# A change to a kernel

A Trainium2 kernel in raw Bass. Each change is traced through the code before it is run; then its result is given, and at the end why.

## The inputs

The reference program's inputs, by name, type and shape:

~~~text
L0_attn_x: float32 [8, 1024, 128]
L0_attn_W_in: float32 [512, 128]
L0_attn_conv_w: float32 [256, 4]
L0_attn_conv_b: float32 [256]
L0_attn_W_x: float32 [96, 256]
L0_attn_W_dt: float32 [256, 64]
L0_attn_b_dt: float32 [256]
L0_attn_A_log: float32 [256, 16]
L0_attn_Dp: float32 [256]
L0_attn_W_out: float32 [128, 256]
L0_ffn_Wqkv: float32 [384, 128]
L0_ffn_bqkv: float32 [384]
L0_ffn_Wo: float32 [128, 128]
L0_ffn_bo: float32 [128]
L0_ffn_g1: float32 [128]
L0_ffn_be1: float32 [128]
L0_ffn_g2: float32 [128]
L0_ffn_be2: float32 [128]
L0_ffn_Wg: float32 [8, 128]
L0_ffn_W1: float32 [8, 128, 512]
L0_ffn_b1: float32 [8, 512]
L0_ffn_W2: float32 [8, 512, 128]
L0_ffn_b2: float32 [8, 128]
~~~

## The kernel

This version passes the check below. Parts that the changes do not touch are left out, as marked.

~~~python
from contextlib import ExitStack
import concourse.bass as bass
from concourse import mybir
ALU = mybir.AluOpType
ACT = mybir.ActivationFunctionType
AX = mybir.AxisListType
F32 = mybir.dt.float32
BF16 = mybir.dt.bfloat16
I32 = mybir.dt.int32
P = 128
SEQS, LENGTH, D = 8, 1024, 128
DI, NST, RANK, TAPS = 256, 16, 64, 4
HEADS, HD, EXPERTS, DF = 4, 32, 8, 512
EPS = 1e-5
LINEAR_FROM = 30.0
HALF = 512
STEPS = SEQS * LENGTH // HALF
CH = DI // P
TT = HALF // P
RING = 4
CM_RING = 8
GROUPS, GT = 16, 4
BLK = 32
BLKS = P // BLK
POS = BLK // SEQS
CAP = SEQS * LENGTH + P
ROW = 2 * D + 1
# ... lines 28 to 32 left out
def mamba(nc, sem, carrier, banks, pairs, sel, ident, half_neg, x, w_in_t, conv_rows, per_channel, w_x_t, w_dt_t, w_out_t, x1, c_rows, late_loads, s_late,
# ... lines 34 to 37 left out
    with ctx:
        ps_y, ps_bx = banks[0:2], banks[2:6]
        m1, m0 = banks[6:8]
# ... lines 41 to 60 left out
        xn = sb("xn", [P, TT, D])
# ... lines 62 to 64 left out
        sp = front["xT"].rearrange("p (c l) -> p c l", c=CH)
        def both(first, second):
            return [first.rearrange("p (a b) -> p a b", a=second.shape[1]), second[:, :, :]]
        xc = both(front["qT"], sb("xc", [P, CH, HALF]))
# ... lines 69 to 71 left out
        u = both(front["xn"], sb("u", [P, CH, HALF]))
# ... lines 73 to 76 left out
        hstate = sb("hstate", [P, (STEPS + SEQS) * NST * CH])
        abuf = sb("abuf", [P, RING, CH, HALF])
        at = 2 * 4 * ROW
        hbuf = arena[:, at:at + RING * CH * HALF].rearrange("p (r c l) -> p r c l", r=RING, c=CH)
        at += RING * CH * HALF
        crep = arena[:, at:at + RING * HALF].rearrange("p (r l) -> p r l", r=RING)
        cm = sb("cm", [P, CM_RING, CH, HALF])
        ygT = sb("ygT", [P, TT, DI])
        yg = sb("yg", [P, CH, HALF])
        tsq = sb("tsq", [P, TT])
# ... lines 87 to 92 stand in the diff
        s_w = sem("w_x_w_dt_loaded")
        s_wo = sem("w_out_loaded")
        s_ident = sem("ident_made")
# ... lines 96 to 115 left out
        s_dbc = sem("dbc_projected")
# ... lines 117 to 124 left out
        s_delta = sem("delta_ready")
        s_u = sem("u_ready")
# ... lines 127 to 135 left out
        s_save = sem("state_saved")
        s_cm = sem("cm_ready")
# ... lines 138 to 160 left out
        def made(g, n):
# ... lines 162 to 184 left out
        def _(sp_):
            def load(dst, src, done):
                sp_.dma_start(dst, src).then_inc(done, 16)
            def load_x(f):
                if past(f, 1):
                    sp_.wait_ge(s_xn, f)
                    sp_.sem_inc(carrier, 1)
                sp_.dma_start(xin[:, :, :], x_t[bass.ds(f, 1)].rearrange("o p t d -> (o p) t d")).then_inc(s_xin, 16)
            def load_residual(t):
                if past(t, 1):
                    sp_.wait_ge(s_x1, t)
                    sp_.sem_inc(carrier, 1)
                sp_.dma_start(xres[:, :, :], x_t[bass.ds(t, 1)].rearrange("o p t d -> (o p) t d")).then_inc(s_xres, 16)
            def store_x1(t):
                sp_.wait_ge(s_x1, t + 1)
                sp_.sem_inc(carrier, 1)
                sp_.dma_start(x1_t[bass.ds(t, 1)].rearrange("o p t d -> (o p) t d"), x1t[:, :, :]).then_inc(s_x1st, 16)
            def store_c(f):
                sp_.wait_ge(s_split, f + 1)
                sp_.sem_inc(carrier, 1)
                if past(f, 2):
                    sp_.wait_ge(s_cm, (f - 1) * NST)
                    sp_.sem_inc(carrier, 1)
                sp_.dma_start(c_rows[parity(f)], dbc[BROW + NST:P, :]).then_inc(s_crows, 16)
            def load_c(g, n):
                k = g * NST + n
                if n == 0:
                    sp_.wait_ge(s_crows, 16 * (g + 1))
                    sp_.sem_inc(carrier, 1)
                if past(k, RING):
                    sp_.wait_ge(s_cm, k - RING + 1)
# ... lines 216 to 221 stand in the diff
                    sp_.wait_ge(s_a, NST * (STEPS - 1))
                    sp_.sem_inc(carrier, 1)
                    sp_.wait_ge(s_u, STEPS - 1)
                    sp_.sem_inc(carrier, 1)
                    sp_.wait_ge(s_x1st, 16 * (STEPS // 2))
                    sp_.sem_inc(carrier, 1)
                    sp_.dma_start(front["xg"][:, j * TT * D:(j + 1) * TT * D], first_rows[j])\
                       .then_inc(S[f"xg_loaded{j}"], 16)
                if n == 4:
                    sp_.wait_ge(s_xc_mm, 2 * STEPS)
# ... lines 232 to 241 stand in the diff
                    if isinstance(g, int) and g == STEPS - 1:
                        ahead(n)
                    if n == (1 if past(g, 1) else 5) and has(g + 3):
                        load_x(g + 3)
                    if n == 3 and not past(g, 1):
                        for dst, src in late_loads:
                            sp_.dma_start(dst, src).then_inc(s_late, 16)
# ... lines 249 to 266 left out
            run_steps(step, sp_)
            store_x1(STEPS - 2)
            load_residual(STEPS - 1)
            sp_.wait_ge(S["v_copied"], 1)
# ... lines 271 to 276 stand in the diff
        def _(pe):
            def turn_x(f):
# ... lines 279 to 281 left out
                for t in range(TT):
                    mm = pe.transpose(bank_x(f)[:, t * P:(t + 1) * P], xn[:, t, :], ident[:, :])
# ... lines 284 to 342 left out
            def state_in(g, n):
# ... lines 344 to 361 left out
                for c in range(CH):
                    if past(k, 2):
                        pe.wait_ge(s_scan, 2 * (k - 2) + c + 1)
                    for j in range(TT):
                        dst = ps_bx[n % 2 * CH + c][:, j * P:(j + 1) * P]
# ... lines 367 to 383 left out
            def sum_state(g, n):
                pe.wait_ge(s_cm, g * NST + n + 1)
# ... lines 386 to 397 left out
            def t_project(t):
# ... lines 399 to 405 left out
                for j in range(TT):
                    for c in range(CH):
# ... lines 408 to 421 stand in the diff
                if n == 9:
                    pe.wait_ge(S["q_copied"], 1)
                    pe.matmul(m1[:, :], w["wqk"][:, D:2 * D], xT, start=True, stop=True).then_inc(S["k_projected"], 1)
                if n == 12:
                    pe.wait_ge(S["k_copied"], HEADS)
                    for i in range(TT):
                        mm = pe.matmul(m1[:, i * D:(i + 1) * D], front["xT"][:, i * P:(i + 1) * P],
                                       w["wqk"][:, 2 * D:3 * D], start=True, stop=True)
# ... lines 430 to 483 left out
            f_xc(1, 0, range(TAPS))
            f_xc(1, 1, (0, 1))
# ... lines 486 to 493 stand in the diff
        def _(act):
            def root(out, var, s_out, count):
                act.activation(out[:, :], var, ACT.Ln, bias=eps[:, 0:1]).then_inc(s_out, 1)
# ... lines 497 to 515 left out
            def f_xnT(f):
# ... lines 517 to 520 left out
                act.activation(xt[:, TAPS - 1:], bank_x(f)[:, :], ACT.Copy).then_inc(s_xnT, 1)
                act.wait_ge(s_halo, 2 * f)
                act.activation(xt[:, 0:TAPS - 1], halo[:, bass.ds(f, 1), :].rearrange("p o k -> p (o k)"),
                               ACT.Copy).then_inc(s_halo, 1)
# ... lines 525 to 527 left out
            def f_xc(f):
# ... lines 529 to 531 left out
                for c in range(CH):
                    act.wait_ge(s_xc_mm, 2 * f + 1 + c)
                    act.activation(xc[parity(f)][:, c, :], bank_xc(f, c)[:, :], ACT.Silu,
                                   bias=cb[:, c:c + 1]).then_inc(s_xc, 1)
# ... lines 536 to 587 left out
            def scaled(g, n):
# ... lines 589 to 591 left out
                if past(g, 1) or n >= 4:
                    act.wait_ge(s_bx, made(g, n - 4) + CH)
# ... lines 594 to 597 left out
            def t_copy(t):
# ... lines 599 to 601 left out
                act.activation(yg[:, :, :], y_pair[:, :, :], ACT.Copy).then_inc(s_yg, 1)
# ... lines 603 to 609 left out
            def norm_ahead(j):
                act.wait_ge(S["b_rstd"], 2 * j + 2)
                if j == 0:
                    act.wait_ge(s_bu, (STEPS - 1) * len(PRODUCT))
                    act.wait_ge(s_ut_mm, STEPS - 1)
                for i in range(TT):
                    c = (j * TT + i) * D
# ... lines 617 to 625 stand in the diff
                    act.activation(front["xT"][:, 0:HALF], m1[:, :], ACT.Copy).then_inc(S["xT_copied"], 1)
                if n == 8:
                    act.wait_ge(S["q_projected"], 1)
                    act.wait_ge(s_u, STEPS - 1)
                    act.wait_ge(s_dbc, STEPS - 1)
# ... lines 631 to 643 stand in the diff
                        ahead(n)
                    if n == 5 and has(g + 2):
# ... lines 646 to 693 left out
            act.activation(aneg[:, :, :], aneg[:, :, :], ACT.Copy, scale=-1.0).then_inc(s_aneg, 1)
            f_softplus(0)
            act.wait_ge(s_aneg, 1)
            decay(0, 0)
# ... lines 698 to 705 stand in the diff
        def _(dve):
            def norm_stats(src, st, mean_var, s_bn, count):
# ... lines 708 to 720 left out
            def f_delta(f):
                dve.wait_ge(s_spln, f + 1)
                if past(f, 2):
                    dve.wait_ge(s_a, (f - 1) * NST)
                    dve.wait_ge(s_u, f - 1)
                dve.scalar_tensor_tensor(out=delta[parity(f)][:, :, :], in0=sp[:, :, :], scalar=LINEAR_FROM,
                                         in1=m_pair[:, :, :], op0=ALU.min, op1=ALU.max).then_inc(s_delta, 1)
            def first_u():
                dve.wait_ge(s_delta, 1)
                dve.wait_ge(s_xc, 2)
                dve.tensor_tensor(u[0][:, :, :], delta[0][:, :, :], xc[0][:, :, :], ALU.mult).then_inc(s_u, 1)
            def scan(g, n):
                k = g * NST + n
                dve.wait_ge(s_a, k + 1)
                if past(k, RING):
                    dve.wait_ge(s_cm, k - RING + 1)
                    if n % 2 == 0:
                        dve.wait_ge(s_save, g * (NST // 2) + (n - RING) // 2 + 1)
# ... lines 739 to 754 left out
            def gate(t):
# ... lines 756 to 759 left out
                dve.tensor_tensor(ygT[:, :, :], y_pair[:, :, :].rearrange("p h (j d) -> p (h j) d", j=2),
                                  zsT[:, parity(t), :, :], ALU.mult).then_inc(s_gate, 1)
# ... lines 762 to 770 left out
            def stats_ahead(j):
                dve.wait_ge(S[f"xg_loaded{j}"], 16)
                if j == 1:
                    dve.wait_ge(S["b_rstd"], 2)
                norm_stats(lambda i: front["xg"][:, (j * TT + i) * D:(j * TT + i + 1) * D], front["stat"], front["mv"],
                           S["b_stats"], j)
                dve.wait_ge(S["b_stats"], 2 * j + 2)
                dve.tensor_scalar(front["vare"][:, :], front["mv"][:, :, 1], EPS, None, ALU.add)
                dve.tensor_scalar(front["nmean"][:, :], front["mv"][:, :, 0], -1.0, None, ALU.mult)\
                   .then_inc(S["b_variance"], 1)
            def v_ahead():
                dve.wait_ge(S["v_projected"], 1)
                dve.wait_ge(s_ub, (STEPS - 1) * (NST // 2))
                dve.wait_ge(s_bx, PE_MADE * (STEPS - 1))
                dve.tensor_tensor(front["vs"].rearrange("p (a i d) -> p a i d", a=2, i=TT)[:, 0],
                                  m1[:, :].rearrange("p (w d) -> p w d", w=TT),
                                  w["rows"][:, 0, :].unsqueeze(1).broadcast_to([P, TT, D]), ALU.add)\
                   .then_inc(S["v_copied"], 1)
# ... lines 789 to 794 stand in the diff
                        ahead(n)
                    if n >= 1:
# ... lines 797 to 811 left out
            def split_biases():
# ... lines 813 to 816 left out
                dve.tensor_scalar(first, first, 1.0 / D, None, ALU.mult).then_inc(bias_chain, 1)
# ... lines 818 to 837 left out
            dve.tensor_tensor(w_tap[:, :, :], cw_rows[:, :, :],
                              w_in[:, 0:DI].unsqueeze(1).broadcast_to([P, TAPS, DI]), ALU.mult).then_inc(s_taps, 1)
            f_stats(1)
            dve.wait_ge(s_wo, 32)
            dve.tensor_reduce(w_mean[:, :], w_out[:, :, :], AX.X, ALU.add).then_inc(s_wout, 1)
            dve.wait_ge(s_wout, 1)
            dve.tensor_scalar(w_mean[:, :], w_mean[:, :], 1.0 / D, None, ALU.mult).then_inc(s_wout, 1)
            dve.wait_ge(s_wout, 2)
            dve.tensor_tensor(w_out[:, :, :], w_out[:, :, :], w_mean[:, :].unsqueeze(2).broadcast_to([P, CH, D]),
                              ALU.subtract).then_inc(s_wout, 1)
            split_biases()
            f_delta(0)
# ... lines 850 to 857 stand in the diff
        def _(pool):
            def f_u(f):
                pool.wait_ge(s_delta, f + 1)
# ... lines 861 to 863 left out
                pool.tensor_tensor(u[parity(f)][:, :, :], delta[parity(f)][:, :, :], xc[parity(f)][:, :, :], ALU.mult).then_inc(s_u, 1)
# ... lines 865 to 875 left out
            def product(g, n):
# ... lines 877 to 882 left out
                pool.tensor_tensor(cm[:, n % CM_RING, :, :], hbuf[:, n % RING, :, :], c, ALU.mult).then_inc(s_cm, 1)
            def save(g, n):
                pool.tensor_copy(hstate[:, bass.ds((g + SEQS) * (NST * CH) + (n - 1) * CH, 2 * CH)],
                                 hbuf[:, (n - 1) % RING:n % RING + 1, :, HALF - 1].rearrange("p n c -> p (n c)"))\
                    .then_inc(s_save, 1)
            def select(part):
                pool.wait_ge(s_sel0, 2 + part)
# ... lines 890 to 892 left out
            def root_ahead(j):
                pool.wait_ge(S["b_variance"], j + 1)
                if j == 1:
                    pool.wait_ge(S["b_normed"], 1)
                pool.tensor_tensor(front["rstd"][:, :], front["vare"][:, :], half_neg[:, :], ALU.pow).then_inc(S["b_rstd"], 1)
                pool.wait_ge(S["b_rstd"], 2 * j + 1)
                pool.tensor_tensor(front["shift"][:, :], front["nmean"][:, :], front["rstd"][:, :], ALU.mult)\
                    .then_inc(S["b_rstd"], 1)
            def masks():
# ... lines 902 to 905 left out
                v = mask_l[:, :].rearrange("p (b m l) -> p b m l", m=POS, l=SEQS)
                pool.affine_select(out=v, in_=v, compare_op=ALU.not_equal, fill=1.0, base=0,
                                   pattern=[[0, BLKS], [-1, POS], [0, SEQS]], channel_multiplier=1)\
                    .then_inc(S["masks_made"], 1)
                v = mask_r[:, :, :].rearrange("p h (m l) -> p h m l", l=SEQS)
                pool.affine_select(out=v, in_=v, compare_op=ALU.not_equal, fill=0.0, base=0,
                                   pattern=[[0, GT * HEADS], [-1, POS], [0, SEQS]], channel_multiplier=1)\
                    .then_inc(S["masks_made"], 1)
# ... lines 914 to 919 stand in the diff
                        ahead(n)
                    if n + 4 in DIAGONAL:
# ... lines 922 to 934 left out
            pool.memset(ident[:, :], 0.0).then_inc(s_sel0, 1)
# ... lines 936 to 945 left out
                    diagonal(0, n)
            masks()
# ... lines 948 to 954 stand in the diff
EARLY_TILES = 28
EARLY_STEPS = 10
OVERLAP = 65
SCALE = HD ** -0.5
def attention(nc, sem, carrier, banks, pairs, sel, ident, half_neg, w, shared, x1, v_rows, routed, expert_loads, sb, arena, front, S):
    ps_s, ps_p, ps_to, ps_ot = banks[0:4]
    a1 = banks[4]
    a0, a2 = banks[6:8]
# ... lines 963 to 968 stand in the diff
    ones = sb("ones", [P, P], BF16)
    xg, xn = (front["xg"].rearrange("p (a i d) -> p a i d", a=2, i=GT),
# ... lines 971 to 976 stand in the diff
    vs = front["vs"].rearrange("p (a i d) -> p a i d", a=2, i=GT)
    vbd = halves[:, 2:4, 0:GT * BLKS * P].rearrange("p a (i b d) -> p a i b d", i=GT, b=BLKS)
    xb = sb("xb", [P, DEEP, GT, D])
    mx = sb("mx", [P, GT * HEADS])
    sub = sb("sub", [P, GT * HEADS, BLK])
    pr = sb("pr", [P, 2, GT, HEADS * BLK])
    pT = sb("pT", [P, GT, P])
    tot = sb("tot", [P, GT * HEADS])
# ... lines 985 to 1018 left out
    part_ = sb("part", [P, EXPERTS])
# ... lines 1020 to 1027 left out
    done = sb("tiles_done", [P, EXPERTS + 1])
    after = sb("place_after_done", [P, 1])
# ... lines 1030 to 1040 left out
    def wide(pair):
        return pair[:, :, 0:2 * WIDE].rearrange("p h (i d) -> p h i d", i=2)
    def later(s, q, made):
        return [j for j in due(s, q) if j >= made]
    def sync(sp):
        def load_x(j):
            if j >= 2:
                sp.wait_ge(S["b_normed"], j - 1)
# ... lines 1049 to 1066 left out
        def store_v(j):
            sp.wait_ge(S["v_copied"], j + 1)
            sp.sem_inc(carrier, 1)
            if j >= 2:
                sp.wait_ge(S[f"vbd_loaded{j % 2}"], 16 * HEADS * (j // 2))
                sp.sem_inc(carrier, 1)
            sp.dma_start(v_rows[j % 2].rearrange("(i p) d -> p i d", p=P), vs[:, j % 2, :, :]).then_inc(S["v_stored"], 16)
        def load_v(j):
# ... lines 1075 to 1081 stand in the diff
                sp.sem_inc(carrier, 1)
            for h in range(HEADS):
                sp.dma_start(vbd[h * BLK:(h + 1) * BLK, j % 2, :, :, h * HD:(h + 1) * HD].rearrange("k i j e -> k (i j) e"),
                             v_rows[j % 2].rearrange("(b k) d -> k b d", k=BLK)[:, :, h * HD:(h + 1) * HD])\
# ... lines 1086 to 1118 left out
    def tensor(pe):
        def turn_x(j):
            pe.wait_ge(S["b_normed"], j + 1)
            if j >= 2:
                pe.wait_ge(S["xn_by_pool"], j - 1)
            if j >= 1:
                pe.wait_ge(S["q_copied"], j)
            for i in range(GT):
                mm = pe.transpose(a0[:, i * P:(i + 1) * P], xn[:, j % 2, i, :], ident[:, :])
            mm.then_inc(S["b_transposed"], 1)
        def project_qk(j):
            pe.wait_ge(S["xT_copied"], j + 1)
            pe.matmul(a0[:, :], w["wqk"][:, 0:D], xT[:, :], start=True, stop=True).then_inc(S["q_projected"], 1)
            if j >= 1:
                pe.wait_ge(S["lx_ready"], j)
# ... lines 1134 to 1141 stand in the diff
            if j == 0:
                pe.wait_ge(S["masks_made"], 2)
# ... lines 1144 to 1148 left out
            pe.wait_ge(S["k_copied"], HEADS * (j + 1))
# ... lines 1150 to 1162 left out
        def sum_values(j):
            pe.wait_ge(S["pT_copied"], j + 1)
            pe.wait_ge(S[f"vbd_loaded{j % 2}"], 16 * HEADS * (j // 2 + 1))
# ... lines 1166 to 1170 left out
        def turn_o(j):
# ... lines 1172 to 1174 left out
            for i in range(GT):
                mm = pe.transpose(ps_ot[:, i * P:(i + 1) * P], o[:, i, :], ident[:, :])
            mm.then_inc(S["o_transposed"], 1)
        def project_o(j):
            pe.wait_ge(S["oT_copied"], j + 1)
            if j == 0:
                pe.wait_ge(S["w1_folded"], EXPERTS)
            pe.wait_ge(S["max_subtracted"], min(j + 3, GROUPS))
            if j >= 1:
                pe.wait_ge(S["lsum_ready"], j)
            for i in range(GT):
                mm = pe.matmul(wide(o_pair)[:, i // 2, i % 2, :], oT[:, i, :], w["wo"][:, :], start=True, stop=True)
            mm.then_inc(S["attn_projected"], 1)
        def ranks(j):
# ... lines 1189 to 1196 left out
            else:
                pe.wait_ge(S["masks_made"], 6)
                pe.wait_ge(S["w1_folded"], EXPERTS)
# ... lines 1200 to 1206 left out
        def fold_gate(part):
            if part == 0:
                pe.wait_ge(S["gap_chain"], 3)
                pe.matmul(a2[:, 0:EXPERTS], part_of_d[:, :].broadcast_to([P, P]), gate[:, :], start=True, stop=True)\
                  .then_inc(S["weights_summed"], 1)
# ... lines 1212 to 1219 left out
            for i in range(GT):
                mm = pe.matmul(wide(v_pair)[:, i // 2, i % 2, D:], xT[:, i * P:(i + 1) * P], centred,
                               start=True, stop=True)
            mm.then_inc(S["weights_summed"], 1)
        def fold_w1(e):
            if e == 0:
                pe.wait_ge(S["gap_chain"], 6)
                pe.wait_ge(S["w1_first_loaded"], 16)
# ... lines 1228 to 1235 stand in the diff
        def early_table(part):
            if part == 0:
                pe.wait_ge(S["carried"], 3 * EARLY_GROUPS)
                pe.matmul(a2[:, 2 * P:2 * P + EXPERTS], ones[:, :], cum_h[:, :], start=True, stop=True).then_inc(S["table_summed"], 1)
            elif part == 1:
                pe.wait_ge(S["early_chain"], 1)
                pe.matmul(a2[:, 2 * P:2 * P + EXPERTS], ones[:, :], more[:, :], start=True, stop=True)\
# ... lines 1243 to 1250 left out
        def late_table(part):
            if part == 0:
                pe.wait_ge(S["carried"], 3 * GROUPS)
                pe.matmul(a2[:, 0:EXPERTS], ones[:, :], cum_h[:, :], start=True, stop=True).then_inc(S["table_summed"], 1)
# ... lines 1255 to 1257 left out
            else:
                left = TILES - EARLY_TILES
                pe.wait_ge(S["table_chain"], TABLE_STEPS - 1)
                for i in range(2):
                    mm = pe.transpose(a2[0:1, i * P:i * P + left], cols[0:left, i:i + 1], ident[0:left, 0:left])
                mm.then_inc(S["table_summed"], 1)
# ... lines 1264 to 1271 stand in the diff
                sum_values(j)
            for j in due(s, 10):
                project_o(j)
            for j in due(s, 3):
                turn_probs(j)
            for j in later(s, -2, 1):
# ... lines 1278 to 1286 stand in the diff
            if s in (51, 52):
                early_table(s - 51)
# ... lines 1289 to 1295 left out
    def scalar(act):
        def b_norm(j):
            act.wait_ge(S["b_rstd"], roots(j + 1))
            if j >= 2:
                act.wait_ge(S["b_transposed"], j - 1)
                act.wait_ge(S["xb_ready"], j - 1)
            for i in range(POOL_TILES, GT):
                a = act.activation(xn[:, j % 2, i, :], xg[:, j % 2, i, :], ACT.Identity,
                                   bias=shift[:, i:i + 1], scale=rstd[:, i:i + 1])
            a.then_inc(S["b_normed"], 1)
        def root(out, var, s_out, before):
            act.activation(out[:, :], var, ACT.Ln, bias=eps1[:, 0:1]).then_inc(s_out, 1)
            act.wait_ge(s_out, before + 1)
            act.activation(out[:, :], out[:, :], ACT.Exp, scale=-0.5).then_inc(s_out, 1)
        def b_root(j):
            act.wait_ge(S["b_stats"], 2 * j + 2)
            act.wait_ge(S["gap_chain"], 3)
            act.wait_ge(S["b_normed"], j)
# ... lines 1314 to 1322 left out
        def norm1(j):
# ... lines 1324 to 1326 left out
            for i in range(GT):
                a = act.activation(pk[:, j % DEEP, i, 0:D], r1[:, j % 2, i, :], ACT.Identity, bias=shift1[:, i:i + 1],
                                   scale=rstd1[:, i:i + 1])
            a.then_inc(S["r1_normed"], 1)
        def copy_xT(j):
# ... lines 1332 to 1339 stand in the diff
            if j >= 2:
# ... lines 1341 to 1348 stand in the diff
                act.activation(kz[r, j % 2, :, h, :], a1[r, :].rearrange("p (w k) -> p w k", w=GT),
                               ACT.Identity, bias=w["bqk"][r, 1:2]).then_inc(S["k_copied"], 1)
        def exponent(j):
# ... lines 1352 to 1355 left out
            act.activation(pr[:, j % 2, :, :], sub[:, :, :].rearrange("p (i h) k -> p i (h k)", h=HEADS), ACT.Exp, scale=SCALE)\
# ... lines 1357 to 1363 left out
        def copy_oT(j):
# ... lines 1365 to 1367 left out
            act.activation(oT[:, :, :], ps_ot[:, :].rearrange("p (i q) -> p i q", i=GT), ACT.Copy)\
               .then_inc(S["oT_copied"], 1)
        def slot(s):
            for j in due(s, 4):
# ... lines 1372 to 1382 stand in the diff
                b_norm(j)
            for j in later(s, -10, 2):
# ... lines 1385 to 1390 left out
    def vector(dve):
# ... lines 1392 to 1400 left out
        def less_mean(out, mean, root, s_out, before, s_used, j):
            dve.wait_ge(s_out, before + 2)
            dve.wait_ge(s_used, j)
            dve.scalar_tensor_tensor(out=out[:, :], in0=mean, scalar=-1.0, in1=root[:, :],
                                     op0=ALU.mult, op1=ALU.mult).then_inc(s_out, 1)
# ... lines 1406 to 1517 left out
        def fold_gate_columns():
# ... lines 1519 to 1521 left out
            dve.tensor_scalar(gap[:, :], gap[:, :], 1.0 / D, None, ALU.mult).then_inc(S["gap_chain"], 1)
# ... lines 1523 to 1526 left out
        def fold_gate(part):
            if part == 0:
                dve.wait_ge(S["weights_summed"], 1)
                dve.tensor_tensor(w["wqk"][:, 3 * D:], gate[:, :], a2[:, 0:EXPERTS], ALU.subtract)\
                   .then_inc(S["gap_chain"], 1)
            else:
                dve.wait_ge(S["weights_summed"], 2)
                dve.tensor_copy(w["wo"][:, D:], a2[:, EXPERTS:2 * EXPERTS]).then_inc(S["gap_chain"], 1)
# ... lines 1535 to 1537 left out
        def split_second_biases():
            chain, parts, second = S["gap_chain"], w["bias_parts"][:, DF:], w["biases"][:, DF:]
            dve.tensor_tensor(second, second, w["rows"][0:EXPERTS, 3, :], ALU.add).then_inc(chain, 1)
# ... lines 1541 to 1546 left out
            dve.tensor_copy(parts[32:32 + EXPERTS, :], bres[:, :]).then_inc(chain, 1)
            dve.wait_ge(chain, 11)
            dve.tensor_tensor(parts[64:64 + EXPERTS, :], bres[:, :], bmid[:, :], ALU.subtract).then_inc(chain, 1)
# ... lines 1550 to 1562 stand in the diff
            if part == 0:
                dve.wait_ge(S["table_summed"], 1)
                dve.tensor_scalar(more[:, :], a2[:, 2 * P:2 * P + EXPERTS], full128, None, ALU.is_ge).then_inc(chain, 1)
            elif part == 1:
                dve.wait_ge(S["table_summed"], 2)
                dve.tensor_copy(early[:, :], a2[:, 2 * P:2 * P + EXPERTS]).then_inc(chain, 1)
                dve.wait_ge(chain, 2)
                dve.tensor_tensor_scan(tend[:, :], onesr[:, :], early[:, :], 0.0, ALU.mult, ALU.add).then_inc(chain, 1)
# ... lines 1571 to 1573 left out
                dve.scalar_tensor_tensor(out=part_[:, :], in0=tend[:, :], scalar=at, in1=early[:, :], op0=ALU.is_le,
                                         op1=ALU.mult).then_inc(chain, 1)
# ... lines 1576 to 1578 left out
                dve.tensor_reduce(tfirst[:, :], part_[:, :], AX.X, ALU.add).then_inc(chain, 1)
            elif part == 2:
# ... lines 1581 to 1586 left out
                dve.tensor_tensor(after[:, :], at, done[:, 0:1], ALU.add).then_inc(chain, 1)
                dve.tensor_scalar(trow[:, :], trow[:, :], float(P), None, ALU.mult).then_inc(chain, 1)
                dve.wait_ge(chain, 8)
                dve.tensor_tensor(cols[:, 1:2], trow[:, :], first[:, :], ALU.add).then_inc(chain, 1)
# ... lines 1591 to 1595 left out
        def late_table(part):
# ... lines 1597 to 1617 left out
            elif part == 2:
# ... lines 1619 to 1624 left out
                dve.scalar_tensor_tensor(out=cols[:, 1:2], in0=trow[:, :], scalar=live[:, 0:1], in1=first[:, :],
                                         op0=ALU.mult, op1=ALU.add).then_inc(chain, 1)
            else:
                left = TILES - EARLY_TILES
                dve.wait_ge(S["table_summed"], 6)
                dve.tensor_copy(shared["tiles"][0:1, :, EARLY_TILES:],
                                a2[0:1, 0:2 * P].rearrange("p (i t) -> p i t", i=2)[:, :, 0:left]).then_inc(chain, 1)
        def slot(s):
# ... lines 1633 to 1647 left out
            for j in later(s, -9, 2):
# ... lines 1649 to 1652 left out
                place(j)
            for j in later(s, -11, 2):
# ... lines 1655 to 1662 stand in the diff
                clear_small()
            if s in (51, 52, 53):
# ... lines 1665 to 1668 left out
                late_table(s - 79)
            if s == 84:
# ... lines 1671 to 1679 stand in the diff
        pool.affine_select(out=before[:, :], in_=before[:, :], compare_op=ALU.is_gt, fill=0.0, base=0,
                           pattern=[[1, P]], channel_multiplier=-1).then_inc(S["masks_made"], 1)
        pool.memset(padrow[:, 0:2 * D], 0.0).then_inc(S["masks_made"], 1)
        pool.tensor_copy(padrow[:, 2 * D:].bitcast(I32), shared["ids"][:, GT * GROUPS:]).then_inc(S["masks_made"], 1)
        def row(i):
            return w["rows"][:, i, :].unsqueeze(1).broadcast_to([P, GT, D])
        def norm_part(j):
            pool.wait_ge(S["b_rstd"], roots(j + 1))
            pool.wait_ge(S["b_transposed"], j - 1)
# ... lines 1689 to 1694 left out
        def with_bias(j):
            pool.wait_ge(S["b_normed"], j + 1)
# ... lines 1697 to 1702 left out
        def scale_logits(j):
# ... lines 1704 to 1707 left out
            pool.tensor_tensor(lg[:, j % 2, :, :], lsum[:, j % 2, :, :],
                               rstd1[:, :].unsqueeze(2).broadcast_to([P, GT, EXPERTS]), ALU.mult).then_inc(S["lg_ready"], 1)
# ... lines 1710 to 1732 left out
def experts(nc, sem, banks, sel, ident, half_neg, w, shared, carrier, routed, out, sb, arena, R):
# ... lines 1734 to 1761 left out
    S = {n: sem("D_" + n) for n in names.split()}
# ... lines 1763 to 1831 left out
    def tensor(pe):
# ... lines 1833 to 1857 left out
        def outward(t):
# ... lines 1859 to 1871 left out
            dst = ps_f[q % 3][:, i * D:(i + 1) * D]
# ... lines 1873 to 1888 left out
    def scalar(act):
# ... lines 1890 to 1910 left out
        def norm_a(q, half):
# ... lines 1912 to 1915 left out
            for i in range(2 * half, min(2 * half + 2, tiles_of(q))):
                a = act.activation(zn[:, q % 2, i, :], summed[:, q % 2, i, :], ACT.Identity,
                                   bias=shift[0][:, i:i + 1], scale=rstd[0][:, i:i + 1])
            if half == 1:
                a.then_inc(S["zn_ready"], 1)
        def norm_b(q, half):
# ... lines 1922 to 1925 left out
            for i in range(2 * half, min(2 * half + 2, tiles_of(q))):
                a = act.activation(z_out[:, q % 2, i, :], z[:, q % 2, i, :], ACT.Identity,
                                   bias=shift[1][:, i:i + 1], scale=rstd[1][:, i:i + 1])
# ... lines 1929 to 2041 left out
def build(nc, x, w_in_t, conv_rows, per_channel, w_x_t, w_dt_t, w_out_t, wqkv_t, bqk, wo_t, wo_rows, wg_t, rows, biases, norm1, w1, w2,
# ... lines 2043 to 2047 left out
    with ExitStack() as ctx:
# ... lines 2049 to 2055 left out
        ident = sb("ident", [P, P])
        half_neg = sb("half_neg", [P, 4])
        w = {"wqk": sb("w_qkv", [P, 3 * D + EXPERTS]), "bqk": sb("b_qk", [P, 2]), "wo": sb("w_o", [P, D + EXPERTS]),
             "wo_rows": sb("w_o_rows", [P, D]),
             "wg": sb("w_g", [P, EXPERTS]), "rows": sb("row_params", [P, 6, D]),
             "biases": sb("biases", [EXPERTS, DF + D]), "bias_parts": sb("bias_parts", [96, DF + D], BF16),
             "norm1": sb("norm1_cols", [P, 3])}
# ... lines 2063 to 2072 left out
        arena = sb("rows_or_blocks", [P, 8 * 4 * ROW])[:, :]
        front = {n: sb(t, [P, 2 * GT * D])[:, :] for n, t in
                 (("xg", "xg_or_delta"), ("xn", "xn_or_u"), ("vs", "vs_or_uT"), ("qT", "qT_or_xc"), ("xT", "xT_or_softplus"))}
        front.update({n: sb("b_" + n, [P, GT]) for n in ("vare", "rstd", "nmean", "shift")})
        front.update(x1t=sb("x1t", [P, GT, D]), stat=sb("b_stat", [P, GT, 6]), mv=sb("b_mv", [P, GT, 2]), mask_l=sb("mask_l", [POS, P], BF16),
                     mask_r=sb("mask_r", [POS, GT * HEADS, BLK], BF16))
        carrier = sem("waits_carried")
# ... lines 2080 to 2089 left out
        S = {n: sem("B_" + n) for n in names.split()}
# ... lines 2091 to 2177 left out
~~~

## The check

Each version is built for the chip and then run in the instruction-level simulator with its race detector on. The run must end, and the outputs must be finite and agree with the reference within bounds. A version can fail by a data race, a semaphore race, a deadlock, NaN or inf, wrong values, a read of memory that it has not written, or a refusal by the build. The simulator fills memory that was never written with NaN and refuses most reads of bytes that still belong to an earlier tile.

## Change 1, to the kernel above

~~~diff
--- before.py
+++ after.py
@@ -87,6 +87,7 @@
         trstd = sb("trstd", [P, TT])
         xres = sb("xres", [P, TT, D])
         x1t = front["x1t"][:, :, :]
+        quarters = arena[:, :].rearrange("p (a x) -> p a x", a=4)
         s_win = sem("w_in_loaded")
         s_wconv = sem("conv_loaded")
         s_wchan = sem("chan_loaded")
@@ -216,6 +217,11 @@
                     sp_.sem_inc(carrier, 1)
                 sp_.dma_start(crep[:, n % RING, :], c_rows[parity(g), n, :].partition_broadcast(P))\
                    .then_inc(s_crep[n % RING], 16)
+            def clear_kz(j):
+                zeros = hstate[:, 0:SEQS * NST * CH]
+                sp_.dma_start(quarters[:, j, 0:TT * HEADS * P].rearrange("p (r z) -> p r z", z=SEQS * NST * CH),
+                              zeros.unsqueeze(1).broadcast_to([P, TT * HEADS * P // (SEQS * NST * CH), SEQS * NST * CH]))\
+                   .then_inc(S["kz_cleared"], 16)
             def ahead(n):
                 if n in (0, 2):
                     j = n // 2
@@ -232,10 +238,7 @@
                     sp_.sem_inc(carrier, 1)
                     sp_.wait_ge(s_consts, 1)
                     sp_.sem_inc(carrier, 1)
-                    zeros = hstate[:, 0:SEQS * NST * CH]
-                    sp_.dma_start(arena[:, 0:TT * HEADS * P].rearrange("p (r z) -> p r z", z=SEQS * NST * CH),
-                                  zeros.unsqueeze(1).broadcast_to([P, TT * HEADS * P // (SEQS * NST * CH), SEQS * NST * CH]))\
-                       .then_inc(S["kz_cleared"], 16)
+                    clear_kz(0)
             def step(g):
                 for n in range(NST):
                     load_c(g, n)
@@ -271,6 +274,11 @@
             sp_.sem_inc(carrier, 1)
             sp_.dma_start(v_rows[0].rearrange("(i p) d -> p i d", p=P),
                           front["vs"].rearrange("p (a i d) -> p a i d", a=2, i=TT)[:, 0]).then_inc(S["v_stored"], 16)
+            sp_.wait_ge(s_cm, STEPS * NST - 2)
+            sp_.sem_inc(carrier, 1)
+            sp_.wait_ge(s_save, STEPS * NST // 2 - 1)
+            sp_.sem_inc(carrier, 1)
+            clear_kz(1)
             store_x1(STEPS - 1)
             sp_.wait_ge(s_late, 16 * len(late_loads))
         @block.tensor
@@ -408,14 +416,26 @@
                         mm = pe.matmul(m0[:, j * P:(j + 1) * P], yg[:, c, j * P:(j + 1) * P], w_out[:, c, :],
                                        start=c == 0, stop=c == CH - 1)
                 mm.then_inc(s_om, 1)
+            def turn_normed(j):
+                for i in range(TT):
+                    c = (j * TT + i) * D
+                    mm = pe.transpose(m1[:, i * P:(i + 1) * P], front["xn"][:, c:c + D], ident[:, :])
+                mm.then_inc(S["b_transposed"], 1)
+            def project_second(part):
+                made, done = (("xT_copied", "q_projected"), ("q_copied", "k_projected"))[part]
+                pe.wait_ge(S[made], 2)
+                pe.matmul(m1[:, :], w["wqk"][:, part * D:(part + 1) * D], front["xT"][:, HALF:2 * HALF],
+                          start=True, stop=True).then_inc(S[done], 1)
             def ahead(n):
                 xT = front["xT"][:, 0:HALF]
                 if n == 5:
                     pe.wait_ge(S["b_normed"], 1)
                     pe.wait_ge(s_z, 2 * STEPS)
-                    for i in range(TT):
-                        mm = pe.transpose(m1[:, i * P:(i + 1) * P], front["xn"][:, i * D:(i + 1) * D], ident[:, :])
-                    mm.then_inc(S["b_transposed"], 1)
+                    turn_normed(0)
+                if n == 14:
+                    pe.wait_ge(S["b_normed"], 2)
+                    pe.wait_ge(S["v_copied"], 1)
+                    turn_normed(1)
                 if n == 7:
                     pe.wait_ge(S["xT_copied"], 1)
                     pe.matmul(m1[:, :], w["wqk"][:, 0:D], xT, start=True, stop=True).then_inc(S["q_projected"], 1)
@@ -486,8 +506,10 @@
             turn_u(0)
             f_xc(1, 1, (2, 3))
             run_steps(step, pe)
+            project_second(0)
             for n in range(NST - 3, NST):
                 sum_state(STEPS - 1, n)
+            project_second(1)
             turn_y(STEPS - 1)
             t_project(STEPS - 1)
         @block.scalar
@@ -617,9 +639,29 @@
                     a = act.activation(front["xn"][:, c:c + D], front["xg"][:, c:c + D], ACT.Identity,
                                        bias=front["shift"][:, i:i + 1], scale=front["rstd"][:, i:i + 1])
                 a.then_inc(S["b_normed"], 1)
+            def copy_k(j):
+                act.wait_ge(S["kz_cleared"], 16 * (j + 1))
+                act.wait_ge(S["k_projected"], j + 1)
+                kz = quarters[:, j, 0:TT * HEADS * P].rearrange("p (i h k) -> p i h k", i=TT, h=HEADS)
+                for h in range(HEADS):
+                    r = slice(h * HD, (h + 1) * HD)
+                    act.activation(kz[r, :, h, :], m1[r, :].rearrange("p (w k) -> p w k", w=TT),
+                                   ACT.Identity, bias=w["bqk"][r, 1:2]).then_inc(S["k_copied"], 1)
+            def copy_second_q():
+                act.wait_ge(S["q_projected"], 2)
+                act.wait_ge(s_u, STEPS - 1)
+                act.wait_ge(s_dbc, STEPS - 1)
+                act.activation(front["qT"][:, HALF:2 * HALF], m1[:, :], ACT.Identity, bias=w["bqk"][:, 0:1])\
+                   .then_inc(S["q_copied"], 1)
             def ahead(n):
                 if n == 4:
                     norm_ahead(0)
+                if n == 12:
+                    norm_ahead(1)
+                if n == 15:
+                    act.wait_ge(S["b_transposed"], 2)
+                    act.wait_ge(s_delta, STEPS)
+                    act.activation(front["xT"][:, HALF:2 * HALF], m1[:, :], ACT.Copy).then_inc(S["xT_copied"], 1)
                 if n == 6:
                     act.wait_ge(S["b_transposed"], 1)
                     act.wait_ge(s_delta, STEPS)
@@ -631,13 +673,7 @@
                     act.activation(front["qT"][:, 0:HALF], m1[:, :], ACT.Identity, bias=w["bqk"][:, 0:1])\
                        .then_inc(S["q_copied"], 1)
                 if n == 10:
-                    act.wait_ge(S["kz_cleared"], 16)
-                    act.wait_ge(S["k_projected"], 1)
-                    kz = arena[:, 0:TT * HEADS * P].rearrange("p (i h k) -> p i h k", i=TT, h=HEADS)
-                    for h in range(HEADS):
-                        r = slice(h * HD, (h + 1) * HD)
-                        act.activation(kz[r, :, h, :], m1[r, :].rearrange("p (w k) -> p w k", w=TT),
-                                       ACT.Identity, bias=w["bqk"][r, 1:2]).then_inc(S["k_copied"], 1)
+                    copy_k(0)
             def step(g):
                 for n in range(NST):
                     if isinstance(g, int) and g == STEPS - 1:
@@ -698,8 +734,9 @@
             f_uT(0)
             scaled(0, 1)
             run_steps(step, act)
-            norm_ahead(1)
+            copy_second_q()
             t_copy(STEPS - 1)
+            copy_k(1)
             t_squares(STEPS - 1)
             t_root(STEPS - 1)
         @block.vector
@@ -789,6 +826,10 @@
             def ahead(n):
                 if n == 2:
                     stats_ahead(0)
+                if n == 8:
+                    stats_ahead(1)
+                if n == 14:
+                    v_ahead()
             def step(g):
                 for n in range(NST):
                     if isinstance(g, int) and g == STEPS - 1:
@@ -850,8 +891,6 @@
             first_u()
             run_steps(step, dve)
             scan(STEPS - 1, NST - 1)
-            v_ahead()
-            stats_ahead(1)
             gate(STEPS - 1)
             t_add(STEPS - 1)
         @block.gpsimd
@@ -914,6 +953,8 @@
             def ahead(n):
                 if n == 3:
                     root_ahead(0)
+                if n == 9:
+                    root_ahead(1)
             def step(g):
                 for n in range(NST):
                     if isinstance(g, int) and g == STEPS - 1:
@@ -948,7 +989,10 @@
             pool.wait_ge(s_sel0, 5)
             run_steps(step, pool)
             product(STEPS - 1, NST - 1)
-            root_ahead(1)
+            pool.wait_ge(s_cm, STEPS * NST)
+            pool.wait_ge(s_save, STEPS * NST // 2 - 1)
+            for j in range(2):
+                pool.memset(quarters[:, 2 + j, 0:TT * BLKS * P], 0.0).then_inc(S["cleared"], 1)
 QUADS = 18
 TILES = 4 * QUADS
 EARLY_GROUPS = 9
@@ -963,6 +1007,8 @@
     o_pair, v_pair = pairs[0], pairs[2]
     WIDE = D + EXPERTS
     DEEP = 4
+    FOLDS = 5
+    fold_banks = (a2, ps_p, a2, ps_p, a2, a2, a2, a2)
     POOL_TILES = 2
     mask_l, mask_r = front["mask_l"], front["mask_r"]
     before = sb("before", [P, P], BF16)
@@ -971,6 +1017,7 @@
               front["xn"].rearrange("p (a i d) -> p a i d", a=2, i=GT))
     stat, mv, rstd, shift = (front[n] for n in ("stat", "mv", "rstd", "shift"))
     xT = front["xT"][:, 0:GT * P]
+    xT_second = front["xT"][:, GT * P:2 * GT * P]
     qT = front["qT"].rearrange("p (a q) -> p a q", a=2)
     halves = arena[:, :].rearrange("p (a x) -> p a x", a=4)
     kz = halves[:, 0:2, 0:GT * HEADS * P].rearrange("p a (i h k) -> p a i h k", i=GT, h=HEADS)
@@ -1075,7 +1122,7 @@
             sp.wait_ge(S["v_stored"], 16 * (j + 1))
             sp.sem_inc(carrier, 1)
             if j < 2:
-                sp.wait_ge(S["cleared"], 2 * j + 1)
+                sp.wait_ge(S["cleared"], j + 1)
                 sp.sem_inc(carrier, 1)
             else:
                 sp.wait_ge(S["values_summed"], j - 1)
@@ -1134,8 +1181,9 @@
             pe.matmul(a1[:, :], w["wqk"][:, D:2 * D], xT[:, :], start=True, stop=True).then_inc(S["k_projected"], 1)
         def project_v(j):
             pe.wait_ge(S["k_copied"], HEADS * (j + 1))
+            pe.wait_ge(S["lx_ready"], j)
             for i in range(GT):
-                mm = pe.matmul(wide(v_pair)[:, i // 2, i % 2, :], xT[:, i * P:(i + 1) * P], w["wqk"][:, 2 * D:],
+                mm = pe.matmul(wide(v_pair)[:, i // 2, i % 2, :], (xT_second if j == 1 else xT)[:, i * P:(i + 1) * P], w["wqk"][:, 2 * D:],
                                start=True, stop=True)
             mm.then_inc(S["v_projected"], 1)
         def scores(j):
@@ -1228,8 +1276,8 @@
             if e == EXPERTS // 2:
                 pe.wait_ge(S["w1_second_loaded"], 16)
             if e >= 2:
-                pe.wait_ge(S["w1_folded"], e - 1)
-            dst = (a2, ps_p)[e % 2]
+                pe.wait_ge(S["w1_folded"], e - 1 if e <= EXPERTS // 2 else e)
+            dst = fold_banks[e]
             pe.matmul(dst[:, :], gap[:, :].broadcast_to([P, P]), w["w1"][:, e, :], start=True, stop=False)
             pe.matmul(dst[:, :], sel[:, e, :], w["bias_parts"][:, 0:DF], start=False, stop=True)\
               .then_inc(S["weights_summed"], 1)
@@ -1264,8 +1312,8 @@
         def slot(s):
             if s in (-5, -4):
                 fold_gate(s + 5)
-            if 0 <= s - 1 < EXPERTS:
-                fold_w1(s - 1)
+            if 0 <= s - FOLDS < EXPERTS:
+                fold_w1(s - FOLDS)
             for j in due(s, 0):
                 scores(j)
             for j in due(s, 5):
@@ -1278,9 +1326,9 @@
                 project_v(j)
             for j in due(s, 7):
                 turn_o(j)
-            for j in later(s, -4, 1):
+            for j in later(s, -4, 2):
                 project_qk(j)
-            for j in later(s, -5, 1):
+            for j in later(s, -5, 2):
                 turn_x(j)
             for j in due(s, 17):
                 ranks(j)
@@ -1332,8 +1380,6 @@
             act.wait_ge(S["b_transposed"], j + 1)
             if j >= 1:
                 act.wait_ge(S["v_projected"], j)
-            if j == 1:
-                act.wait_ge(S["weights_summed"], 2)
             act.activation(xT[:, :], a0[:, :], ACT.Copy).then_inc(S["xT_copied"], 1)
         def copy_q(j):
             act.wait_ge(S["q_projected"], j + 1)
@@ -1341,8 +1387,6 @@
                 act.wait_ge(S["scores"], j - 1)
             act.activation(qT[:, j % 2, :], a0[:, :], ACT.Identity, bias=w["bqk"][:, 0:1]).then_inc(S["q_copied"], 1)
         def copy_k(j):
-            if j < 2:
-                act.wait_ge(S["cleared"], 2 * j)
             act.wait_ge(S["k_projected"], j + 1)
             for h in range(HEADS):
                 r = slice(h * HD, (h + 1) * HD)
@@ -1372,11 +1416,11 @@
                 copy_pT(j)
             for j in due(s, 2):
                 exponent(j)
-            for j in later(s, -4, 1):
+            for j in later(s, -4, 2):
                 copy_xT(j)
             for j in due(s, 8):
                 copy_oT(j)
-            for j in later(s, -3, 1):
+            for j in later(s, -3, 2):
                 copy_q(j)
                 copy_k(j)
             for j in later(s, -6, 2):
@@ -1550,13 +1594,13 @@
         def fold_w1(e):
             dve.wait_ge(S["weights_summed"], 2 + e + 1)
             dve.scalar_tensor_tensor(out=w["w1"][:, e, :], in0=w["w1"][:, e, :], scalar=w["norm1"][:, 0:1],
-                                     in1=(a2, ps_p)[e % 2][:, :], op0=ALU.mult, op1=ALU.add).then_inc(S["w1_folded"], 1)
+                                     in1=fold_banks[e][:, :], op0=ALU.mult, op1=ALU.add).then_inc(S["w1_folded"], 1)
         def clear_small():
             dve.memset(done[:, EXPERTS:], 0.0)
             dve.memset(onesr[:, :], 1.0)
             dve.memset(cum[:, :], 0.0)
             dve.memset(cum_h[:, :], 0.0).then_inc(S["kz_cleared"], 1)
-            dve.wait_ge(S["kz_cleared"], 17)
+            dve.wait_ge(S["kz_cleared"], 33)
         at, at128, full128 = (shared["place"][:, i:i + 1] for i in range(3))
         def early_table(part):
             chain = S["early_chain"]
@@ -1655,8 +1699,8 @@
                 b_stats(j)
             if s in (-5, -4):
                 fold_gate(s + 5)
-            if 0 <= s - 2 < EXPERTS:
-                fold_w1(s - 2)
+            if 0 <= s - FOLDS - 1 < EXPERTS:
+                fold_w1(s - FOLDS - 1)
             if s == 11:
                 split_second_biases()
             if s == 9:
@@ -1671,9 +1715,6 @@
                 late_table(3)
         return slot
     def gpsimd(pool):
-        pool.memset(vbd[:, 0, :, :, :], 0.0).then_inc(S["cleared"], 1)
-        pool.memset(kz[:, 1, :, :, :], 0.0).then_inc(S["cleared"], 1)
-        pool.memset(vbd[:, 1, :, :, :], 0.0).then_inc(S["cleared"], 1)
         pool.memset(before[:, :], 1.0).then_inc(S["masks_cleared"], 1)
         pool.memset(ones[:, :], 1.0).then_inc(S["masks_made"], 1)
         pool.wait_ge(S["masks_cleared"], 3)
~~~

### Trace

1. Hunks in order.
 - Mamba names: `quarters`, a four-way view of `arena`.
 - SP: `clear_kz(j)` replaces the inline clear, with a second call near the end; semaphore `kz_cleared`.
 - PE: `turn_normed(1)` at n == 14, then `project_second(0)` and `(1)` after the steps; bank `m1`.
 - ACT: `norm_ahead(1)` at n == 12, second xT copy at n == 15, `copy_second_q`, `copy_k(1)`.
 - DVE: `stats_ahead(1)` at n == 8, `v_ahead` at n == 14.
 - Pool: `root_ahead(1)` at n == 9, two memsets of `quarters[:, 2 + j]` with `cleared`.
 - Attention: `FOLDS`, `fold_banks`, `xT_second`; the `cleared` wait in `load_v`; a `lx_ready` wait in `project_v`; folds delayed in PE and DVE; group 1 removed from `project_qk`, `turn_x`, `copy_xT`, `copy_q`, `copy_k`; two waits dropped; 33 in `clear_small`; three memsets dropped.

2. Arena geometry. Width is 8 * 4 * 257 = 8224, so a quarter is 2056. `hbuf` starts at 2 * 4 * 257 = 2056 and holds four slots of 1024: 2056, 3080, 4104, 5128, ending at 6152. `crep` runs 6152 to 8200. `clear_kz(1)` writes 4 * 4 * 128 = 2048 columns, 2056 to 4104, exactly slots 0 and 1. Is anything still using them? The last occupants are n = 12 and 13 of step 15. `sp_.wait_ge(s_cm, STEPS * NST - 2)` is 254, the product of n = 13, and its scan precedes it. `s_save` at 127 = 15 * 8 + 7 is the save of pair (12, 13). Closed by those two waits. The source is 256 columns repeated 8 times, 2048 in all.

3. Pool memsets: quarter 2 covers 4112 to 6160, quarter 3 covers 6168 to 8216. They overlap slots 2 and 3 and `crep`. `pool.wait_ge(s_cm, STEPS * NST)` covers all 256 products, which are the readers of `hbuf` and `crep` printed; the saves are covered to 127. Attention's `vbd` is `halves[:, 2:4, ...]`, the same bytes. `load_v(j)` waits `cleared` at j + 1, and memset j supplies that count. The shape 4 * 4 * 128 fits.

4. Can `kz_cleared` be met by mixed increments? `copy_k(0)` waits 16 at ACT n = 10. The second DMA needs product 13, hence scan 13, which needs a decay that an ACT queue stopped at n = 10 would not have reached in its usual order; the exact line is left out. `clear_small` adds 1 and waits 33 = 32 + 1. Nothing in the printed lines contradicts the counts.

5. Chain on `m1` (bank 6): v projection at PE n = 12, `v_ahead` at DVE n = 14, `turn_normed(1)` after `pe.wait_ge(S["v_copied"], 1)`, ACT copy after `b_transposed` 2, `project_second(0)` after `xT_copied` 2, `copy_second_q` after `q_projected` 2, `project_second(1)` after `q_copied` 2, `copy_k(1)` after `k_projected` 2. Every reuse has a wait on the previous reader.

6. Does that chain hang? DVE n = 14 comes before the scan of n = 13 (the tail does `scan(STEPS - 1, NST - 1)`, so the loop scans n - 1). `v_ahead` needs PE n = 12, which needs ACT n = 10, which needs PE n = 9. PE n = 14 needs `b_normed` 2 from ACT n = 12, which needs `b_rstd` 4 from Pool n = 9, which needs DVE n = 8 and ACT n = 4. All point backwards. After the loop, `project_second(1)` waits only on ACT's `copy_second_q`, placed before `t_copy`. No cycle here.

7. Buffers of the second half. `front["xn"]` is u[0], last used by step 14; `norm_ahead(0)` already waited for `s_bu` and `s_ut_mm` through it. `rstd` is rewritten after `b_normed` 1, `vare` and `nmean` after `b_rstd` 2. The second xT half is softplus space, released by `s_delta` at 16. The second qT half is xc[0], with `s_u` and `s_dbc` at 15. The layout of uT under `vs` is left out.

8. Attention, dropped wait `weights_summed` 2 in `copy_xT(1)`: it kept group 0's xT for `fold_gate`. Now the first overwrite is `copy_xT(2)`, after `act.wait_ge(S["v_projected"], j)` = 2, and `project_v(1)` sits behind `fold_gate` on PE. Matmuls start and complete in program order according to the Trainium skill's PSUM page. `project_v(1)` writes banks 4 and 5 after `lx_ready` 1. The first write of `a0` is `turn_x(2)`, behind `project_v(1)`, which waited for `k_copied` 8 and hence `copy_k(1)`.

9. Folds. PE now runs `fold_w1(s - FOLDS)`: e = 0 at s = 5, e = 3 at 8, e = 5 at 10, e = 6 at 11, e = 7 at 12. DVE folds e at s = e + 6. Banks: e = 4 needs e = 2 read, wait 3; e = 5 needs e = 4 read, wait 5; e = 7 waits 7. `fold_banks` agrees with the waits.

10. Who else waits on `w1_folded`? `project_o` is not in the diff: `if j == 0: pe.wait_ge(S["w1_folded"], EXPERTS)`, so 8. It is called by `for j in due(s, 10): project_o(j)`. The body of `due` is left out. If q is the offset from a group's start and group 0 starts at s = 0, group 0 falls in slot 10. Do the printed numbers support this? `project_o` also waits `max_subtracted` at 3, which suits a four-slot spacing; `early_table` at 51 after ranks of group 8 at 4 * 8 + 17 = 49, and `late_table` at 79 after 4 * 15 + 17 = 77, agree with a zero start.

11. PE queue at s = 10, in code order: `fold_w1(5)`, then `project_o(0)`. At that point PE has issued folds 0 to 5, so DVE can raise `w1_folded` to at most 6. The wait wants 8. Folds 6 and 7 are at s = 11 and 12 on the same queue, behind the wait. Only DVE's `fold_w1` is seen to raise this semaphore, one per expert, each after PE's `weights_summed`. PE therefore never passes. Before the change the last fold was at s = 8 on PE and s = 9 on DVE, so the same wait was met.

12. Could a different place for `project_o(0)` save it? It would have to be after slot 12. The choice of `a2` for e = 4 to 7 points the other way: `o_pair` is banks 0 and 1, and `ps_p` is bank 1, so folds 5 and 7 were moved off a bank that `project_o` takes from slot 10. `ranks`, also waiting for 8, has offset 17 and is unaffected.

13. Weighing. The mamba moves, clears and renamed views close by waits. The stop at `project_o(0)` holds on every schedule, since it is PE waiting for its own later matmuls. The forecast is a deadlock in the attention phase. The residual doubt is the unprinted `due`.

Verdict before the run: it deadlocks (chance of passing: 5 in 100).

### Result

The version deadlocked.

~~~text
DeadlockException: Deadlock detected!
simulate(): machine quiescent with 6 timeline(s) still parked — deadlock:
  Core 0: DVE waits for PE, PE waits for DVE.
  The program has branches, so an instruction said to be still to come may never run.
  Core 0: DVE is stuck at I-16754 (EventSemaphore, just before kernel.py:1465): B_v_projected (Sem121) is 3 and must be >= 4. PE I-10602 (Matmult, kernel.py:1186) would add 1, but comes 9 instructions after I-10592, where PE is stuck; 12 more instructions would add to it.
  Core 0: PE is stuck at I-10592 (EventSemaphore, just before kernel.py:1234): B_w1_folded (Sem129) is 5 and must be >= 8. DVE I-16782 (TensorScalarPtr, kernel.py:1596) would add 1, but comes 21 instructions after I-16754, where DVE is stuck; 2 more instructions would add to it.
  Core 0: PL is stuck at I-18931 (TensorTensor, kernel.py:1742): B_r1_ready (Sem143) is 0 and must be >= 1. DVE I-16762 (TensorTensor, kernel.py:1507) would add 1, but comes 7 instructions after I-16754, where DVE is stuck; 15 more instructions would add to it.
  Core 0: ACT is stuck at I-15230 (EventSemaphore, just before kernel.py:1406): B_probs_transposed (Sem134) is 2 and must be >= 3. PE I-10611 (Matmult, kernel.py:1209) would add 1, but comes 16 instructions after I-10592, where PE is stuck; 13 more instructions would add to it.
  ... the rest is left out
~~~

## Trying a fix

Step 11 found it: PE at I-10592 is `project_o(0)` wanting `B_w1_folded` 8 while it holds 5, and DVE at I-16754 wants `B_v_projected` 4. Only folds 1 and 3 use `ps_p`, which `o_pair` shares, so the wait should count 4.

~~~diff
--- before.py
+++ after.py
@@ -1227,5 +1227,5 @@
             pe.wait_ge(S["oT_copied"], j + 1)
             if j == 0:
-                pe.wait_ge(S["w1_folded"], EXPERTS)
+                pe.wait_ge(S["w1_folded"], EXPERTS // 2)
             pe.wait_ge(S["max_subtracted"], min(j + 3, GROUPS))
             if j >= 1:
~~~

Four folds are read by DVE before `project_o(0)`, and `fold_w1(5)` already waited for 5, so PE passes. Folds 4 to 7 use only `a2`, and `ranks` keeps its wait for 8. The risk is the later part of the run: folds 6 and 7 wait for a DVE fold of the same slot, whose left-out predecessors might wait for PE, and the early stop may have hidden a race. Chance of passing: 82 in 100.

The patched version passed the check.

The run bears out the patch as a cure: both queues get past slot 10 and every fold and move of the change stays, though it was not run on a chip. In the reason given for the patch, "which `o_pair` shares" is a guess, likely right, since `pairs` is not printed. The lowered wait gives up nothing; PE's own `fold_w1(5)` has already waited for 5, so dropping the line would likely serve too.

## Why change 1 failed

The rule comes from code and message: a queue may not wait for a count that needs its own later instructions. In the passing kernel the same line was harmless: PE issued the last fold in slot 8 and DVE finished it in slot 9. A chip would hang too (not run); the Trainium skill's hang page lists unsatisfiable waits as a cause.

The trace in hindsight. Step 11 decided it, with the right wait, semaphore and slot. Its "at most 6" is a bound; the message shows 5, because DVE stopped earlier on `B_v_projected`, a second leg of the cycle that the trace did not follow. A wait for 6 would therefore hang as well: DVE's sixth fold stands behind its wait for `B_v_projected` 4, and the matmul that raises it stands behind PE's wait.

Steps 10 and 12 rested on the unprinted `due`; the stop of PE settles that doubt. The banks of `o_pair` in step 12 and of `v_pair` in step 8 were inferred without the definition of `pairs`, and step 8's place for `project_v(1)` rested on `due` as well. Step 6's absence of a cycle in the first phase is borne out, since the run reached attention. The trace named no second fault, and the patched version's pass showed none.

To carry over. When a change delays producers in a slot schedule, look up every wait on their semaphore, including those outside the diff, and count how many increments the waiting engine's own queue has enabled by that slot. Follow the producing queue's earlier waits too, since they can hold the count lower still. If such a wait is lowered, the new count must be reachable at that point and must still cover the buffers that the wait protects.
